# A change to a kernel

A Trainium2 kernel in raw Bass. Each change is traced through the code before it is run; then its result is given, and at the end why.

## The inputs

From the reference program:

~~~python
kernel_name = 'mk_flamingo_gated_d2_seqx_r4_202a75'
~~~

The reference program's inputs, by name, type and shape:

~~~text
x: float32 [4, 512, 256]
ctx_1024: float32 [4, 512, 256]
g_xattn: float32 [2]
g_ffn: float32 [2]
L0_xattn_Wq: float32 [256, 256]
L0_xattn_Wk: float32 [256, 256]
L0_xattn_Wv: float32 [256, 256]
L0_xattn_Wo: float32 [256, 256]
L0_ffn_w1s: float32 [256, 1024]
L0_ffn_w2s: float32 [256, 1024]
L0_ffn_w3s: float32 [1024, 256]
L0_ffn_W1: float32 [8, 256, 1024]
L0_ffn_W2: float32 [8, 256, 1024]
L0_ffn_W3: float32 [8, 1024, 256]
L0_ffn_Wg: float32 [256, 8]
L1_xattn_Wk: float32 [256, 256]
L1_xattn_Wv: float32 [256, 256]
L1_xattn_bv: float32 [256]
L1_xattn_Wq: float32 [256, 256]
L1_xattn_bq: float32 [256]
L1_xattn_Wo: float32 [256, 256]
L1_xattn_bo: float32 [256]
L1_ffn_W_exp: float32 [256, 1024]
L1_ffn_b_exp: float32 [1024]
L1_ffn_up_weights: float32 [10, 512, 2, 2]
L1_ffn_up_bias: float32 [1024]
L1_ffn_down_weights: float32 [10, 512, 2, 2]
L1_ffn_W_con: float32 [1024, 256]
L1_ffn_b_con: float32 [256]
L1_ffn_down_bias: float32 [256]
~~~

## The kernel

This version passes the check below. Parts that the changes do not touch are left out, as marked.

~~~python
from contextlib import ExitStack
import numpy as np
import concourse.bass as bass
from concourse import mybir
F32 = mybir.dt.float32
F32R = mybir.dt.float32r
I32 = mybir.dt.int32
U32 = mybir.dt.uint32
ALU = mybir.AluOpType
ACT = mybir.ActivationFunctionType
AX = mybir.AxisListType
P = 128
B, L, D = 4, 512, 256
T = B * L // P
TB = L // P
KD = D // P
# ... lines 17 to 19 left out
KF = F // P
NE = 8
NT = T + NE - 1
# ... lines 23 to 25 left out
U = 2 * P
# ... lines 27 to 34 left out
def build(nc, x, xT, ctxT, gates, wq0, wkv0, wo0, wg, wexp, wk1, wv1, wq1, wo1, bo1,
          weT, uplow, dnlow, high, cols, wc, bc, db, out):
    with ExitStack() as ctx:
# ... lines 38 to 69 left out
        BK = sb("BK", [P, KD])
        IDENT = sb("IDENT", [P, P])
# ... lines 72 to 92 left out
        ROWS = sb("ROWS", [P, 9 * D])
# ... lines 94 to 98 left out
        X2T = ROWS[:, 7 * D:9 * D].rearrange("p (r k t) -> p r k t", r=2, k=KD)
# ... lines 100 to 106 left out
        HA = sb("HA", [P, KF, P])
# ... lines 108 to 129 left out
        HBT = HA
# ... lines 131 to 142 left out
        PLACE = flatA[:, 2048:2048 + T * 2 * NT].rearrange("p (t n) -> p t n", t=T)
        after_place = 2048 + T * 2 * NT
        TOPS = flatA[:, after_place:after_place + T * (NT + 1)].rearrange("p (t n) -> p t n", t=T)
        HERE = flatV[:, KF * D:KF * D + T * P].rearrange("p (t m) -> p t m", t=T)
# ... lines 147 to 191 left out
        BVB = HA[:, 0:KD, :]
        BVO = BIAS[:, 0, :]
        WEFFL = [G[:, :], HA[:, :, :].rearrange("p k t -> p (k t)")]
# ... lines 195 to 206 left out
        PB = [ctx.enter_context(nc.psum_tensor(f"bank{i}", [P, 512], F32)) for i in range(8)]
# ... lines 208 to 226 left out
        oh_ok h1_done h2_done gelu_done mult_done y_done y_added av_prod av_half recip""".split()
# ... lines 228 to 309 left out
        def tile(n):
            return n // 2, n % 2
        def first(jp, n):
            return isinstance(jp[0], int) and num(jp) < n
# ... lines 314 to 343 left out
        FOLD = [PB[n] for n in (1, 2, 3, 4)]
# ... lines 345 to 349 left out
        def _(sp):
# ... lines 351 to 401 left out
            sp.wait_ge(s["y_done"], T)
# ... lines 403 to 429 left out
        def _(gp):
# ... lines 431 to 456 left out
            done = [0]
            def run(ins):
                done[0] += 1
                ins.then_inc(pool, 1)
            def settle():
                gp.wait_ge(pool, done[0])
# ... lines 463 to 538 left out
            fetch(0)
            fetch(1)
            def high(n, m, width, stage, at):
                for q in range(4):
                    c0, c1, cf = high_pair(n, stage, q)
                    settle()
                    for i, (src, k) in enumerate(((c0, 0), (c1, 1), (c0, 2), (c1, 3))):
                        run(gp.tensor_scalar(TMPH[:, i, 0:width], m[:, src, :], cf[k], 1.0, ALU.mult, ALU.mult))
                    settle()
                    run(gp.tensor_tensor(m[:, c0, :], TMPH[:, 0, 0:width], TMPH[:, 1, 0:width], ALU.add))
                    run(gp.tensor_tensor(m[:, c1, :], TMPH[:, 2, 0:width], TMPH[:, 3, 0:width], ALU.add))
                    if at + q < NT:
                        fetch(at + q)
            fetch(2)
            fetch(3)
            fetch(4)
            fetch(5)
            gp.wait_ge(c_in, 16 * 5)
            gp.wait_ge(late_in, 16 * 4)
            gp.wait_ge(z_first, 6 * 4)
            for i, st in enumerate(reversed(range(HIGH - 1))):
                high(1, Z, D, st, 6 + 4 * i)
            settle()
            gp.nop().then_inc(z_high, 1)
            gp.wait_ge(rt_sb, KF)
            for st in range(HIGH):
                high(0, RT, W1P, st, 14 + 4 * st)
            settle()
            run(gp.tensor_tensor(BH[:, :], RT[:, :, D], UPB, ALU.add))
            settle()
            gp.nop().then_inc(rt_high, 1)
            for r in range(2):
                gp.wait_ge(ys_out[r], 16 * ((NT + 1 - r) // 2))
            def gather(u):
                if u >= 2:
                    gp.wait_ge(x2_added, u - 1)
                for q in range(2):
                    t = 2 * u + q
                    gp.indirect_dma_start(out=YG[:, t % TB, :], out_offset=None, in_=ys,
                                          in_offset=bass.IndirectOffsetOnAxis(ap=POS[:, t:t + 1], axis=0))\
                        .then_inc(gathered[u % 2], 16)
            def roots(u, at, eps, rstd):
                gp.wait_ge(c[eps], u + 1)
                gp.tensor_tensor(RS[:, at:at + 2], VE[:, at:at + 2], spread(MHALF[:, :], 1, 2), ALU.pow)\
                    .then_inc(c[rstd], 1)
            gp.wait_ge(pos_ready, 1)
            gather(0)
            gather(1)
            roots(0, 0, "c_eps", "c_rstd")
            roots(1, 0, "c_eps", "c_rstd")
            gather(2)
            roots(0, 2, "d_eps", "d_rstd")
            roots(2, 0, "c_eps", "c_rstd")
            for u in range(1, UNITS):
                if u + 2 < UNITS:
                    gather(u + 2)
                if u + 2 < UNITS:
                    roots(u + 2, 0, "c_eps", "c_rstd")
                roots(u, 2, "d_eps", "d_rstd")
        @block.tensor
        def _(pe):
            def product(dst, lhs, rhs, chunks, signal=None):
                for k in range(chunks):
                    last = pe.matmul(dst, lhs(k), rhs(k), start=(k == 0), stop=(k == chunks - 1))
                if signal is not None:
                    last.then_inc(signal, 1)
            def parts(dst, lhs, rhs, chunks, signal=None):
                for k in range(chunks):
                    (lh, ll), (rh, rl) = lhs(k), rhs(k)
                    for n, (a, b) in enumerate(((lh, rh), (lh, rl), (ll, rh))):
                        last = pe.matmul(dst, f32r(a), f32r(b), start=(k == 0 and n == 0),
                                         stop=(k == chunks - 1 and n == 2))
                if signal is not None:
                    last.then_inc(signal, 1)
            def flip(bank, src, signal, n=KD):
                for k in range(n):
                    last = pe.transpose(bank[:, k * P:(k + 1) * P], src[:, k * P:(k + 1) * P], IDENT[:, :])
                last.then_inc(signal, 1)
            pe.nop().then_inc(slot_uses, 1)
            pe.wait_ge(consts, 6)
# ... lines 619 to 634 stand in the diff
                if first(t3, 1):
                    pe.wait_ge(wg_in, 48)
                    pe.wait_ge(slot_in[2], 16)
                else:
                    pe.wait_ge(s["x2T_sb"], n3)
                flip(PB[3], AO[:, :], s["aT_done"])
            def out_rows(t3):
                n3 = num(t3)
                pe.wait_ge(s["aT_sb"], n3 + 1)
# ... lines 644 to 655 stand in the diff
            def gate(t3):
                pe.wait_ge(s["x2T_sb"], num(t3) + 1)
                product(PB[5][:, 0:NE], lambda k: X2T[:, t3[1], k, :], lambda k: WG[:, k, :], KD, s["gate_done"])
            def step(of):
                t0, t3, t4 = of(0), of(3), of(4)
                if t3 is not None:
                    attended(t3)
                if t4 is not None:
                    up_half(t4, 1)
                if t3 is not None:
                    out_rows(t3)
                if t0 is not None and first(t0, 1):
                    warm(PB[0], 8)
                    pe.wait_ge(exact, 6)
                    pe.wait_ge(wq_in, 16)
                    product(PB[5][:, 0:D], lambda k: rounded(ONES[:, :]), lambda k: WQ0[:, k, :], KD,
                            s["early_ps"])
                    pe.wait_ge(w_in, 32)
                    product(PB[6][:, 0:D], lambda k: CTX[:, 0, k, :], lambda k: WKV0[:, k, 0:D], KD, s["early_ps"])
                    pe.wait_ge(s["wq_ready"], 1)
                    queries(t0)
                    product(PB[4][:, D:2 * D], lambda k: CTX[:, 0, k, :], lambda k: WKV0[:, k, D:2 * D], KD,
                            s["kv_done"])
                elif t0 is not None:
                    n = num(t0)
                    pe.wait_ge(tile_in[t0[1]], 48 * t0[0] + 48)
                    pe.wait_ge(s["kv_sb"], n)
                    product(PB[4][:, :], lambda k: CTX[:, t0[1], k, :], lambda k: WKV0[:, k, :], KD,
                            s["kv_done"])
                    if t4 is None:
# ... lines 686 to 695 stand in the diff
                    gate(t3)
                    up_half(t3, 0)
                if t0 is not None and first(t0, 2) and not first(t0, 1):
                    fold_up()
            def warm(bank, n):
                for _ in range(n):
                    pe.matmul(bank[:, 0:P], IDENT[:, :], IDENT[:, :], start=True, stop=True)
            def queries(t0):
                pe.wait_ge(tile_in[t0[1]], 48 * t0[0] + 48)
                if not first(t0, 1):
                    pe.wait_ge(s["qk_prod"], num(t0))
                product(PB[1][:, 0:D], lambda k: XT[t0[1]][:, k, :], lambda k: WQ0[:, k, :], KD, s["q_done"])
            def pair_products():
                pe.wait_ge(c_in, 16 * 5)
                for bank, a, b in ((PB[6], WQ1, WK1), (PB[7], WV1, WO1)):
                    for m in range(KD):
                        product(bank[:, m * D:(m + 1) * D], lambda k: a[:, k, m * P:(m + 1) * P], lambda k: b[:, k, :],
                                KD, pair_ps if m == KD - 1 else None)
                for m in range(KD):
                    product(PB[2][:, m:m + 1], lambda k: WK1[:, k, m * P:(m + 1) * P], lambda k: BQ[:, k:k + 1], KD,
                            pair_ps if m == KD - 1 else None)
            def fold_up():
                pe.wait_ge(pair_sb, 3)
                pe.wait_ge(bvb_ready, KD)
                product(PB[2][:, 0:D], lambda k: BVB[:, k, :], lambda k: WO1[:, k, :], KD, pair_ps)
                pe.wait_ge(e_up, 1)
                pe.wait_ge(we_in, 16)
                for m in range(KF):
                    if m >= 2:
                        pe.wait_ge(rt_sb, m - 1)
                    product(PB[6 + m % 2][:, 0:W1P], lambda k: GROW[:, 1, m * P:(m + 1) * P],
                            lambda k: WET[:, m, :], 1, rt_ps)
                pe.wait_ge(rt_sb, KF)
                pe.wait_ge(pair_sb, 4)
            def ranks():
                pe.wait_ge(exact, 6)
                pe.wait_ge(s["oh_ok"], 1)
                pe.matmul(PB[1][:, 0:T * NE], f32r(ABOVE[:, :]), f32r(OH[:, :, :].rearrange("p t e -> p (t e)")),
                          start=True, stop=False)
                for t in range(T - 1):
                    last = pe.matmul(PB[1][:, (t + 1) * NE:T * NE].rearrange("p (t e) -> p t e", e=NE),
                                     f32r(ONES[:, :]), f32r(spread(OH[:, t:t + 1, :], 1, T - 1 - t)),
                                     start=False, stop=(t == T - 2))
                last.then_inc(rank_ps, 1)
                pe.matmul(PB[4][:, 0:T * NE], f32r(ONES[:, :]), f32r(OH[:, :, :].rearrange("p t e -> p (t e)")),
                          start=True, stop=True).then_inc(rank_ps, 1)
            def inverse():
                for t in range(T):
                    if t % 8 == 0:
                        pe.wait_ge(here_ok, 3 + t // 8)
                    last = pe.matmul(PB[4][:, 0:2 * NT], f32r(HERE[:, t, :]), f32r(PLACE[:, t, :]),
                                     start=(t == 0), stop=(t == T - 1))
                last.then_inc(rank_ps, 1)
# ... lines 749 to 771 stand in the diff
                return [pe.value_load(TAB[0:1, r, n:n + 1], min_val=lo, max_val=hi)
                        for r, (lo, hi) in enumerate([(0, SLOTS - 1)] + SLOTS * [(16, 64)])]
            held_for = {}
            def expert_flip(t0):
                n = num(t0)
                if first(t0, 1):
                    pe.wait_ge(slot_in[0], 16)
                    pe.wait_ge(s["y_added"], T)
                else:
                    for k in range(SLOTS):
                        pe.wait_ge(slot_in[k], held_for[n][1 + k])
                    pe.wait_ge(e["sT_lo"], n)
                pe.wait_ge(xs_in[t0[1]], 16 * t0[0] + 16)
# ... lines 785 to 790 stand in the diff
                    if not first(t1, 1):
                        pe.wait_ge(e["b_gelu"], 2 * n + hf - 1)
                    if hf and n >= SPLIT1:
                        pe.wait_ge(e["sT_lo"], n + 1)
                        pe.wait_ge(e["w1_lo"], n - SPLIT1 + 1)
                        parts(PB[2][:, :], lambda k: (XSTH[t1[1]][:, k, :], XSTL[t1[1]][:, k, :]),
                              lambda k: (W1H[:, k, :], W1L[:, k, :]), KD, e["b_h1"])
                        continue
                    product(PB[1 + hf][:, :], lambda k: XST[:, t1[1], k, :],
                            lambda k: slot_part(slot, k * F + hf * 512, 512), KD, e["b_h1"])
                if t0 is not None:
                    if n == 0:
                        pe.wait_ge(tables, 1)
                    held_for[n + 1] = placed(n + 1)
                    expert_flip(t0)
                pe.wait_ge(e["sT_lo"], n + 1)
                for hf in range(2):
                    at = slice(hf * 512, (hf + 1) * 512)
                    pe.wait_ge(e["w2_lo"], 2 * n + hf + 1)
                    if not first(t1, 1):
                        pe.wait_ge(e["b_mult"], 2 * n + hf - 1)
                    parts(PB[3 + hf][:, :], lambda k: (XSTH[t1[1]][:, k, :], XSTL[t1[1]][:, k, :]),
                          lambda k: (W2H[:, k, at], up_low(n)[:, k, at]), KD, e["b_h2"])
            def expert_down(t2):
                n2 = num(t2)
                if not first(t2, 1):
                    pe.wait_ge(e["by_sb"], n2)
                w3h, w3l = down_parts(n2)
                for r in range(2):
                    pe.wait_ge(e["hT_lo"], 2 * n2 + r + 1)
                    pe.wait_ge(e["w3_lo"], 2 * n2 + r + 1)
                    for k in range(4 * r, 4 * r + 4):
                        for i, (a, b) in enumerate(((HBT, w3h), (HBT, w3l), (HBTL, w3h))):
                            last = pe.matmul(PB[7][:, 0:D], f32r(a[:, k, :]), f32r(b[:, k, :]),
                                             start=(k == 0 and i == 0), stop=(k == KF - 1 and i == 2))
                last.then_inc(slot_uses, 1)
            def fold_turn(n):
                k, m0 = n // 4, 2 * (n % 4)
                if n == 0:
                    pe.wait_ge(rt_high, 1)
                if n >= 4:
                    pe.wait_ge(wm_sb, n - 3)
                for h in range(2):
                    last = pe.transpose(FOLD[n % 4][:, h * P:(h + 1) * P],
                                        RT[:, m0 + h, k * P:(k + 1) * P], IDENT[:, :])
                last.then_inc(wm_ps, 1)
            def step_b(of):
                t0, t1, t2 = of(0), of(1), of(2)
                if t2 is not None:
                    n2 = num(t2)
                    for r in range(2):
                        pe.wait_ge(e["b_mult"], 2 * n2 + 1 + r)
                        if not first(t2, 1):
                            pe.wait_ge(e["hT_lo"], 2 * n2 + r - 1)
                        flip(PB[5 + r], HB[:, r * 512:(r + 1) * 512], e["hT_done"], 4)
                if t1 is not None:
                    expert_up(t1, t0)
                elif t0 is not None:
                    expert_flip(t0)
                if t2 is not None:
                    if n2 == NT - 1:
                        for n in range(4):
                            fold_turn(n)
                    expert_down(t2)
            sweep_b(step_b)
            def fill(use, make):
                bank, k, before = ring(*use)
                if before:
                    pe.wait_ge(ring_free[k], before)
                make(bank, ring_full[k])
            def flips(bank, at, u, ready, signal):
                for q in range(2):
                    pe.wait_ge(c[ready], 2 * u + q + 1)
                    for k in range(KD):
                        last = pe.transpose(bank[:, (KD * q + k) * P:(KD * q + k + 1) * P],
                                            XNC[:, at + q, k * P:(k + 1) * P], IDENT[:, :])
                last.then_inc(c[signal], 1)
            def queries(u):
                pe.wait_ge(c["c_xT_sb"], u + 1)
                def make(bank, full):
                    for m in range(KD):
                        at = slice(m * P, (m + 1) * P)
                        parts(bank[:, m * U:(m + 1) * U], lambda k: (WQK[k][:, at], WQKL[k][:, at]),
# ... lines 874 to 958 left out
            def last_rows():
                d = UNITS - 1
                banks = (PB[1], PB[3])
                def down_part(i):
                    pe.wait_ge(c["h_split"], 4 * d + i + 1)
                    for q in range(2):
                        at = slice(q * P, (q + 1) * P)
                        for k in (2 * i, 2 * i + 1):
                            for n, (a, b) in enumerate(((H4, MDN), (H4, MDNL), (H4L, MDN))):
                                last = pe.matmul(banks[q][:, 0:D], f32r(a[:, k, at]), f32r(b[:, k, :]),
                                                 start=(k == 0 and n == 0), stop=(k == KF - 1 and n == 2))
                        if i == 3:
                            last.then_inc(c["last_down"], 1)
                def down_around_flips(bank, full):
                    at = slice(P, 2 * P)
                    for k in range(KF):
                        if k == 2:
                            flips(PB[5], 2, d, "d_xn", "d_xT")
                        for n, (a, b) in enumerate(((H4, MDN), (H4, MDNL), (H4L, MDN))):
                            last = pe.matmul(bank[:, 0:D], f32r(a[:, k, at]), f32r(b[:, k, :]),
                                             start=(k == 0 and n == 0), stop=(k == KF - 1 and n == 2))
                    last.then_inc(full, 1)
# ... lines 981 to 988 left out
            def fold(i):
                def make(bank, full):
                    for h in range(2):
                        m = 2 * i + h
                        product(bank[:, h * D:(h + 1) * D], lambda k: EC[:, m * P:(m + 1) * P],
# ... lines 994 to 1014 left out
        def _(act):
            def gelu(t4, hf):
                n = 2 * num(t4) + hf
                act.wait_ge(s["h1_done"], n + 1)
                if not first(t4, 1):
                    act.wait_ge(s["mult_done"], n - 1)
                act.activation(G[:, hf * 512:(hf + 1) * 512], PB[6][:, :], ACT.Gelu).then_inc(s["gelu_done"], 1)
# ... lines 1022 to 1045 left out
            def normal_rows(t3):
                act.wait_ge(s["x2T_done"], num(t3) + 1)
                act.activation(X2T[:, t3[1], :, :].rearrange("p k t -> p (k t)"), PB[3][:, 0:D], ACT.Copy)\
# ... lines 1049 to 1068 left out
            def step(of):
                t0, t1, t3, t4 = of(0), of(1), of(3), of(4)
                if t4 is not None:
                    gelu(t4, 0)
# ... lines 1073 to 1076 left out
                if t4 is not None:
                    gelu(t4, 1)
# ... lines 1079 to 1324 left out
        def _(dve):
# ... lines 1326 to 1407 left out
            def add_shared(t4):
                n4 = num(t4)
                dve.wait_ge(s["y_done"], n4 + 1)
                dve.scalar_tensor_tensor(X[:, n4, :], PB[2][:, 0:D], TG[:, 2:3], X[:, n4, :],
                                         ALU.mult, ALU.add).then_inc(s["y_added"], 1)
            def step(of):
                t0, t1, t2, t3, t4 = of(0), of(1), of(2), of(3), of(4)
# ... lines 1415 to 1418 left out
                if t4 is not None:
                    mult(t4, 0)
# ... lines 1421 to 1424 left out
                if t4 is not None:
                    mult(t4, 1)
# ... lines 1427 to 1446 left out
                if t4 is not None:
                    add_shared(t4)
# ... lines 1449 to 1492 left out
            def mult(t, hf):
                n = 2 * num(t) + hf
                dve.wait_ge(s["gelu_done"], n + 1)
                dve.wait_ge(s["h2_done"], n + 1)
                dve.tensor_tensor(HA[:, 4 * hf:4 * hf + 4, :].rearrange("p k t -> p (k t)"),
                                  PB[7][:, :], G[:, hf * 512:(hf + 1) * 512], ALU.mult)\
                    .then_inc(s["mult_done"], 1)
# ... lines 1500 to 1648 left out
            def lower(lo, value, high, done):
                dve.tensor_tensor(f32r(lo), value, rounded(high), ALU.subtract).then_inc(done, 1)
# ... lines 1651 to 1698 left out
            def lower_queries(u):
                bank, k, _ = ring("queries", u)
                dve.wait_ge(c["q_high"], KD * u + KD)
                for m in range(KD):
                    last = dve.scalar_tensor_tensor(f32r(QTL[:, m, :]), bank[:, m * U:(m + 1) * U], BK[:, m:m + 1],
                                                    rounded(QT[:, m, :]), ALU.add, ALU.subtract)
                last.then_inc(ring_free[k], 1)
# ... lines 1706 to 1901 left out
~~~

## The check

Each version is built for the chip and then run in the instruction-level simulator with its race detector on. The run must end, and the outputs must be finite and agree with the reference within bounds. A version can fail by a data race, a semaphore race, a deadlock, NaN or inf, wrong values, a read of memory that it has not written, or a refusal by the build. The simulator fills memory that was never written with NaN and refuses most reads of bytes that still belong to an earlier tile. The race detector takes semaphore waits and drains, with what follows from them, as order. Queue order serves between TensorE's matmuls and transposes, except in the row-tile case below; on another engine it does not order a compute instruction's write after an earlier compute instruction's read, whatever the distance. It also counts as data races, when nothing orders them, two engines on one PSUM bank and 32-partition quadrant, reads included; two matmuls from different row tiles of one tiling mode into one bank and quadrant; and two Pool instructions in which different Q7 cores both read or both write the same 16 partitions, the cores being counted from each operand's start partition. A wait on an engine's compute instruction covers its earlier compute instructions. Most reads of SBUF or PSUM bytes last written under another tensor's name are refused, padding included.

## Change 1, to the kernel above

~~~diff
--- before.py
+++ after.py
@@ -619,16 +619,17 @@
             W1 = SLOT[:, 2, 0:KD * F].rearrange("p (k f) -> p k f", k=KD)
             W2 = SLOT[:, 2, KD * F:2 * KD * F].rearrange("p (k f) -> p k f", k=KD)
             W3 = SLOT[:, 2, 2 * KD * F:WS].rearrange("p (c d) -> p c d", c=KF)
-            def up_half(t3, hf):
+            def up_half(t3, hf, start=0, stop=8):
                 n = 2 * num(t3) + hf
-                for bank, w, done, free in ((PB[6], W1, "h1_done", "gelu_done"),
-                                            (PB[7], W2, "h2_done", "mult_done")):
-                    if not (first(t3, 1) and hf == 0):
+                for i in range(start, stop):
+                    bank, w, done, free = ((PB[6], W1, "h1_done", "gelu_done"),
+                                           (PB[7], W2, "h2_done", "mult_done"))[i // 4]
+                    q = i % 4
+                    m = 4 * hf + q
+                    if q == 0 and not (first(t3, 1) and hf == 0):
                         pe.wait_ge(s[free], n)
-                    for q in range(4):
-                        m = 4 * hf + q
-                        product(bank[:, q * P:(q + 1) * P], lambda k: w[:, k, m * P:(m + 1) * P],
-                                lambda k: X2T[:, t3[1], k, :], KD, s[done] if q == 3 else None)
+                    product(bank[:, q * P:(q + 1) * P], lambda k: w[:, k, m * P:(m + 1) * P],
+                            lambda k: X2T[:, t3[1], k, :], KD, s[done] if q == 3 else None)
             def attended(t3):
                 n3 = num(t3)
                 pe.wait_ge(s["a_ready"], n3 + 1)
@@ -644,12 +645,18 @@
                 if not first(t3, 1):
                     pe.wait_ge(s["lg_sb"], n3)
                 product(PB[5][:, 0:D], lambda k: AT[:, k, :], lambda k: WO0[:, k, :], KD, s["o_done"])
-            def down_rows(t4):
+            def down_rows(t4, start=0, stop=KF):
                 n4 = num(t4)
-                pe.wait_ge(s["mult_done"], 2 * n4 + 2)
-                if not first(t4, 1):
-                    pe.wait_ge(s["y_added"], n4)
-                product(PB[2][:, 0:D], lambda k: HA[:, k, :], lambda k: W3[:, k, :], KF, s["y_done"])
+                for k in range(start, stop):
+                    if k == 0:
+                        pe.wait_ge(s["mult_done"], 2 * n4 + 1)
+                        if not first(t4, 1):
+                            pe.wait_ge(s["y_added"], n4)
+                    if k == 4:
+                        pe.wait_ge(s["mult_done"], 2 * n4 + 2)
+                    last = pe.matmul(PB[2][:, 0:D], HA[:, k, :], W3[:, k, :], start=(k == 0), stop=(k == KF - 1))
+                if stop == KF:
+                    last.then_inc(s["y_done"], 1)
             def normal_rows(t3):
                 pe.wait_ge(s["xn2_ready"], 3 * num(t3) + 3)
                 flip(PB[3], XH[:, t3[1], :], s["x2T_done"])
@@ -686,10 +693,13 @@
                         queries(t0)
                     if first(t0, 2):
                         pair_products()
+                last_step = t4 is not None and t0 is None
                 if t4 is not None:
-                    down_rows(t4)
+                    down_rows(t4, 0, 6 if last_step else KF)
                 if t3 is not None:
                     normal_rows(t3)
+                if last_step:
+                    down_rows(t4, 6)
                 if t0 is not None and t4 is not None:
                     queries(t0)
                 if t3 is not None:
@@ -749,23 +759,27 @@
             def drain():
                 a, b, c = tile(T - 3), tile(T - 2), tile(T - 1)
                 attended(b)
+                up_half(a, 1, 0, 1)
                 out_rows(b)
-                up_half(a, 1)
+                up_half(a, 1, 1)
                 normal_rows(b)
+                down_rows(a, 0, 2)
                 gate(b)
-                down_rows(a)
-                up_half(b, 0)
+                down_rows(a, 2)
+                up_half(b, 0, 0, 7)
                 attended(c)
+                up_half(b, 0, 7)
                 out_rows(c)
                 up_half(b, 1)
                 normal_rows(c)
+                down_rows(b, 0, 1)
                 gate(c)
-                down_rows(b)
+                down_rows(b, 1)
                 ranks()
                 up_half(c, 0)
                 up_half(c, 1)
                 inverse()
-                down_rows(c)
+                down_rows(c, 0, 7)
             sweep_a(pe, step)
             drain()
             def placed(n):
@@ -785,6 +799,8 @@
                 flip(PB[0], XS[:, t0[1], :], e["sT_done"])
             def expert_up(t1, t0):
                 n = num(t1)
+                if n == 0:
+                    down_rows(tile(T - 1), 7)
                 slot = held_for.pop(n)[0] if n else 0
                 pe.wait_ge(e["sT_sb"], n + 1)
                 for hf in range(2):
~~~

### Trace

1. The diff, hunk by hunk.
   - `up_half` becomes a walk over i = start..stop-1, with 0 to 3 on PB[6]/`W1` and 4 to 7 on PB[7]/`W2`. It touches `h1_done`, `h2_done`, `gelu_done` and `mult_done`.
   - `down_rows` becomes a walk over k on PB[2], reading `HA` and `W3`. Its `mult_done` wait is split in two, and `y_done` is incremented only when `stop == KF`.
   - `step` gains `last_step`, which puts `normal_rows` between k = 5 and k = 6.
   - `drain` interleaves parts of `up_half` and `down_rows`, and ends with `down_rows(c, 0, 7)`.
   - `expert_up` gains `down_rows(tile(T - 1), 7)` when n == 0.

2. Sizes. T = 4·512/128 = 16. `HA` is [P, KF, P], and one half of `mult` writes four chunks of it, so KF = 8 and F = 1024. `tile(15)` is (7, 1).

3. `up_half` with its default arguments. For i = 0 the wait is `gelu_done` ≥ n, followed by four products in PB[6]. The product at q == 3 signals `h1_done`. For i = 4 the wait is `mult_done` ≥ n, followed by four products in PB[7] and `h2_done` at i = 7. These are the old waits, products and signals in the old order. Split calls such as (0, 1) and (1, 8), or (0, 7) and (7, 8), cover each i once, so each half still signals once per counter. No `product` is cut in the middle, so a later `start=True` in the same bank finds only finished column groups. It clears bits and not data, which leaves those groups intact.

4. `down_rows`, the wait split. For k = 0 the wait is `mult_done` ≥ 2·n4+1. That is `mult(t, 0)`, which writes `HA[:, 0:4, :]`. For k = 4 the wait is ≥ 2·n4+2, and that instruction writes `HA[:, 4:8, :]`. Each chunk is read after its writer. The old gate on `y_added` ≥ n4 still protects PB[2] before k = 0. For n4 = 7 the values are 15, 7 and 16.

5. Can a later `mult` overwrite `HA` under a part of `down_rows` not yet issued? `mult(b, 0)` waits for `h2_done` ≥ 2·num(b)+1, which comes from i = 7 of `up_half(b, 0)`. In `drain`, `down_rows(a, 2)` precedes every part of `up_half(b, 0)`. By the Trainium skill's TensorE page, matmuls start and complete in program order, so that signal covers the reads of `HA`. For c, `up_half(c, 0)` comes after `down_rows(b, 1)`. In `step`, `up_half(t3, 0)` comes after `down_rows(t4, 6)`. This closes.

6. Do the moved parts in `drain` form a cycle?
   - `up_half(a, 1, 0, 1)` waits for `gelu_done` ≥ 2·13+1 = 27, which is `gelu(a, 0)`. That needs `h1_done` ≥ 27, signalled by `up_half(a, 0)` in the step before.
   - `down_rows(a, 0, 2)` waits for `mult_done` ≥ 27 and `y_added` ≥ 13, both fed by products already issued.
   - `up_half(b, 0, 0, 7)` waits for `gelu_done` ≥ 28 and `mult_done` ≥ 28, fed by `up_half(a, 1)`, which is complete by then.
   - `down_rows(b, 0, 1)` waits for `mult_done` ≥ 29 and `y_added` ≥ 14, fed by `up_half(b, 0)` and `down_rows(a, 2)`.

   The ACT and DVE orders in their drains are left out. The printed producers are all earlier on the PE queue.

7. PB[2] while a group is open. Between the parts of a tile's `down_rows`, `gate` writes PB[5] and `normal_rows` writes PB[3]. Neither clears bits of PB[2]. In `step` with `last_step`, t0 is None, so `queries(t0)`, `pair_products` and `fold_up` do not run inside the group. This closes for the parts inside `drain` and `step`.

8. The last tile. `down_rows(c, 0, 7)` issues k = 0 to 6. `stop == KF` is 7 == 8, which is false, so nothing increments `y_done`. Tiles 0 to 14 have given 15 increments. The sixteenth belongs to `down_rows(tile(T - 1), 7)`, now inside `expert_up` under n == 0. What waits for it?
   - `add_shared` for tile 15: `dve.wait_ge(s["y_done"], n4 + 1)`, so 16. Only after it does `y_added` go from 15 to 16.
   - SP: `sp.wait_ge(s["y_done"], T)`, so 16.
   - PE itself: `expert_flip` has `pe.wait_ge(s["y_added"], T)` under `first(t0, 1)`.

9. Is that PE wait before or after the moved matmul? In `step_b`, expert tile 0 is first t0, with t1 still None. The branch `elif t0 is not None: expert_flip(t0)` runs. `num(t0)` is 0, so `first(t0, 1)` holds, and the waits are `slot_in[0]` ≥ 16 and then `y_added` ≥ 16. Only in the next step is tile 0 the t1, and only then does `expert_up` with n = 0 issue k = 7 and the `y_done` increment.

10. Could `sweep_b`, which is left out, call `expert_up` for tile 0 before its `expert_flip`? Inside `expert_up` with n = 0, the nested call is `expert_flip(t0)` after `held_for[n + 1] = placed(n + 1)`, so that t0 is tile 1. For tile 1, `expert_flip` reads `held_for[n]` in its else branch, which fits this pairing. The flip of tile 0 therefore cannot be the nested one, since its t1 would be tile -1. `expert_up` also waits for `sT_sb` ≥ 1 for tile 0, a copy of the PB[0] result of that flip. So the flip of tile 0 comes first.

11. Could `y_added` reach 16 by another route? The printed increment is one per tile in `add_shared`, each behind its own `y_done`. The count of T in the passing kernel is exactly those sixteen. With `y_done` at 15, the DVE stays before the add of tile 15, and `y_added` stays at 15. PE waits for 16, and the matmul that would release DVE sits behind that wait in the same PE stream. The cycle is PE `y_added` ≥ 16 → DVE `y_done` ≥ 16 → PE matmul k = 7, issued later. SP waits at `y_done` ≥ 16 as well. No timing escapes it.

12. Other effects of the same move. PB[2] would be held open across `step_b`. The b_h1 product for hf = 1 that writes PB[2] comes after the moved part in `expert_up`, so the accumulation itself would be whole. This point is never reached.

13. Weighing. The split waits, the `HA` reuse and the open group on PB[2] close on the printed lines. The deferred k = 7 does not: its signal is needed, through DVE, by a wait that PE meets one step earlier. This is certain on every schedule, and nothing found before it fails. The forecast is a run that stops with PE in `expert_flip` of expert tile 0, `y_done` at 15 and `y_added` at 15.

Verdict before the run: it deadlocks (chance of passing: 2 in 100).

### Result

The version deadlocked.

~~~text
DeadlockException: Deadlock detected!
simulate(): machine quiescent with 10 timeline(s) still parked — deadlock:
  Core 0: PE waits for DVE, DVE waits for PE.
  The program has branches, so an instruction said to be still to come may never run.
  Core 0: PE is stuck at I-1570 (EventSemaphore, just before kernel.py:615): y_added (Sem154) is 15 and must be >= 16. DVE I-8965 (TensorScalarPtr, kernel.py:1427) would add 1, but DVE is stuck at it.
  Core 0: DVE is stuck at I-8965 (TensorScalarPtr, kernel.py:1427): y_done (Sem153) is 15 and must be >= 16. PE I-1573 (Matmult, kernel.py:657) would add 1, but comes 3 instructions after I-1570, where PE is stuck.
  Core 0: ACT is stuck at I-6558 (Activation, kernel.py:1179): sT_done (Sem166) is 0 and must be >= 1. PE I-1572 (Matmult, kernel.py:615) would add 1, but comes 2 instructions after I-1570, where PE is stuck; 22 more instructions would add to it.
  Core 0: PL is stuck at I-535 (RegisterMove, just before kernel.py:533): sT_done (Sem166) is 0 and must be >= 1. PE I-1572 (Matmult, kernel.py:615) would add 1, but comes 2 instructions after I-1570, where PE is stuck; 22 more instructions would add to it.
  Core 0: SP is stuck at I
~~~

## Trying a fix

Steps 8, 9 and 11 found this fault. PE is stuck at I-1570 with `y_added` at 15. DVE I-8965 waits with `y_done` at 15 for PE I-1573, which comes three instructions after I-1570. The ACT and PL entries follow; SP's is cut.

~~~diff
--- before.py
+++ after.py
@@ -790,4 +790,5 @@
                 n = num(t0)
                 if first(t0, 1):
+                    down_rows(tile(T - 1), 7)
                     pe.wait_ge(slot_in[0], 16)
                     pe.wait_ge(s["y_added"], T)
@@ -800,6 +801,4 @@
             def expert_up(t1, t0):
                 n = num(t1)
-                if n == 0:
-                    down_rows(tile(T - 1), 7)
                 slot = held_for.pop(n)[0] if n else 0
                 pe.wait_ge(e["sT_sb"], n + 1)
~~~

The k = 7 matmul now precedes every wait of the first `expert_flip`, so `y_done` reaches 16 and DVE can raise `y_added` to 16. Preceding `slot_in[0]` also avoids needing a load that may stand behind SP's `y_done` wait. The matmul runs once, after k = 6, with no other PB[2] write between. The expert phase was not reached in the failed run, so a hidden race there remains a small risk. Chance of passing: 93 in 100.

The patched version passed the check.

The run confirms that the wait for `y_added` in the first `expert_flip` can now be met; the patched version was not run on a chip. The patch cures the cycle. It gives up the deferral past the first flip: k = 7 now directly follows k = 6 on PE, so the split of tile 15 no longer places any work between them. The other splits stay. Putting k = 7 ahead of `slot_in[0]` rests on a guess at left-out SP lines.

## Why change 1 failed

The deciding rule is that an engine's stream cannot pass its own wait to reach the increment that the wait needs. It follows from each engine running its own instruction stream in order. In the kernel before the change, the whole of `down_rows(c)` was issued in `drain`, ahead of every wait of `expert_flip`. A chip would hang too; the Trainium skill's page on debugging hangs lists an unsatisfiable set of semaphore waits as a usual cause.

The trace in hindsight. The forecast was right. Steps 8 and 9 decided it, and steps 10 and 11 closed the escape routes. Step 10 inferred the order of the left-out `sweep_b` from `held_for` and `sT_sb`, and the order of the PE instructions in the message bears it out. Step 6 left the ACT and DVE drain orders open; `y_added` at 15 shows that tiles 0 to 14 were completed, and the patched version passed with the interleaved `drain` otherwise unchanged. Step 12 found the PB[2] accumulation whole but did not ask what orders the `add_shared` read before the hf = 1 overwrite; the patched version keeps the `y_added` wait in `expert_flip`, ahead of that product.

To carry over. When the last matmul of an accumulation and its semaphore increment are deferred to a later function, list every wait the same engine meets before that point and follow each through the other engines to see whether it needs that increment. Issue the deferred matmul before such a wait. If the wait must move instead, place it after the deferred matmul and still before the first access that it protects.
